# A change to a kernel

A Trainium2 kernel in Tile for eight cores. Each change is traced through the code before it is run; then its result is given, and at the end why.

## The inputs

From the reference program:

~~~python
kernel_name = 'mk_prb_d1_jaxref_r8_7be27f'
_drawn_inputs = setup_float32
def setup_float32(seed: int=0):
    np.random.seed(seed)
    _w = jnp.asarray
    def _L0_attn_setup():
        import jax, jax.numpy as jnp
        import numpy as np
        N, L, D_IN, H, HD, D_OUT = (4, 256, 128, 16, 64, 128)
        DIM = H * HD
        key = jax.random.key(0)
        ks = jax.random.split(key, 5)
        s_in = 1.0 / np.sqrt(D_IN)
        s_d = 1.0 / np.sqrt(DIM)
        return {'data': jax.random.normal(ks[0], (N, L, D_IN), jnp.float32), 'W_qkv': jax.random.uniform(ks[1], (D_IN, 3 * DIM), jnp.float32, -s_in, s_in), 'b_qkv': jax.random.uniform(ks[2], (3 * DIM,), jnp.float32, -s_in, s_in), 'W_out': jax.random.uniform(ks[3], (DIM, D_OUT), jnp.float32, -s_d, s_d), 'b_out': jax.random.uniform(ks[4], (D_OUT,), jnp.float32, -s_d, s_d)}
    _L0_attn_in = _L0_attn_setup()
    def _L0_ffn_setup():
        import jax, jax.numpy as jnp
        import numpy as np
        from jax import lax
        T, B, I, M, O = (32, 64, 128, 128, 128)
        def _xavier(key, shape):
            fan_out, fan_in = shape
            limit = float(np.sqrt(6.0 / (fan_in + fan_out)))
            return jax.random.uniform(key, shape, jnp.float32, -limit, limit)
        key = jax.random.key(0)
        ks = jax.random.split(key, 9)
        x = jax.random.normal(ks[0], (T, B, I), jnp.float32)
        return {'x': x, 'wf': _xavier(ks[1], (M, I)), 'uf': _xavier(ks[2], (M, M)), 'bf': jnp.zeros((M,), jnp.float32), 'wi': _xavier(ks[3], (M, I)), 'ui': _xavier(ks[4], (M, M)), 'bi': jnp.zeros((M,), jnp.float32), 'wc': _xavier(ks[5], (M, I)), 'uc': _xavier(ks[6], (M, M)), 'bc': jnp.zeros((M,), jnp.float32), 'wo': _xavier(ks[7], (O, I)), 'uo': _xavier(ks[8], (O, M)), 'bo': jnp.zeros((O,), jnp.float32), 'in_c': jnp.zeros((M,), jnp.float32)}
    _L0_ffn_in = _L0_ffn_setup()
    _d = {'L0_attn_data': _L0_attn_in['data'], 'L0_attn_W_qkv': _L0_attn_in['W_qkv'], 'L0_attn_b_qkv': _L0_attn_in['b_qkv'], 'L0_attn_W_out': _L0_attn_in['W_out'], 'L0_attn_b_out': _L0_attn_in['b_out'], 'L0_ffn_wf': _L0_ffn_in['wf'], 'L0_ffn_uf': _L0_ffn_in['uf'], 'L0_ffn_bf': _L0_ffn_in['bf'], 'L0_ffn_wi': _L0_ffn_in['wi'], 'L0_ffn_ui': _L0_ffn_in['ui'], 'L0_ffn_bi': _L0_ffn_in['bi'], 'L0_ffn_wc': _L0_ffn_in['wc'], 'L0_ffn_uc': _L0_ffn_in['uc'], 'L0_ffn_bc': _L0_ffn_in['bc'], 'L0_ffn_wo': _L0_ffn_in['wo'], 'L0_ffn_uo': _L0_ffn_in['uo'], 'L0_ffn_bo': _L0_ffn_in['bo'], 'L0_ffn_in_c': _L0_ffn_in['in_c']}
    _x0 = _d['L0_attn_data']
    _d['L0_attn_data'] = jax.random.normal(jax.random.fold_in(jax.random.key(0), 1), (8, 512, 128), dtype=_x0.dtype)
    del _x0
    return _d
def setup_float32(seed=0):
    import zlib
    import numpy as np
    out = dict(_drawn_inputs(seed))
    spreads = {'L0_ffn_bf': (0.0, 0.736),
     'L0_ffn_bi': (0.0, 0.698),
     'L0_ffn_bc': (0.0, 0.1),
     'L0_ffn_bo': (0.0, 0.1),
     'L0_ffn_in_c': (0.0, 0.8)}
    factors = {'L0_attn_W_qkv': 3.775, 'L0_attn_b_out': 3.666}
    for name, (base, spread) in spreads.items():
        noise = np.random.default_rng([zlib.crc32(name.encode()), seed]).standard_normal(out[name].shape)
        drawn = base * np.exp(spread * noise) if base else spread * noise
        out[name] = jnp.asarray(drawn.astype(out[name].dtype))
    for name, factor in factors.items():
        out[name] = (out[name] * factor).astype(out[name].dtype)
    return out
def setup_inputs():
    return {k: jnp.asarray(v).astype(jnp.bfloat16) for k, v in setup_float32(0).items()}
~~~

## The kernel

This version passes the check below.

~~~python
from contextlib import ExitStack
import concourse.bass as bass
from concourse import mybir
from concourse.masks import make_identity
from concourse.replica_groups import get_cc_xor_peer_info
AF = mybir.ActivationFunctionType
ALU = mybir.AluOpType
BF = mybir.dt.bfloat16
F32 = mybir.dt.float32
ET = mybir.EngineType
PSUM = bass.MemoryType.PSUM
ALL8 = [list(range(8))]
NP = 8
def input_shard_spec():
    return {"L0_attn_data": (("core_a", "core_b", "hbm"), None, None)}
def kernel(tc, ins, outs):
    nc = tc.nc
    full = lambda h: h[tuple(slice(None) for _ in h.shape)]
    ins = {k: full(v) for k, v in ins.items()}
    out = full(outs[0])
    with ExitStack() as es:
        cp = es.enter_context(tc.tile_pool(name="const", bufs=1))
        wp = es.enter_context(tc.tile_pool(name="work", bufs=2))
        ppool = es.enter_context(tc.tile_pool(name="pp", bufs=4))
        ps_s = es.enter_context(tc.tile_pool(name="ps_s", bufs=2, space=PSUM))
        ps_pv = es.enter_context(tc.tile_pool(name="ps_pv", bufs=1, space=PSUM))
        ps_y = es.enter_context(tc.tile_pool(name="ps_y", bufs=1, space=PSUM))
        ps_m = es.enter_context(tc.tile_pool(name="ps_m", bufs=2, space=PSUM))
        xl = cp.tile([128, 8, 64], BF, name="xl")
        call = cp.tile([128, 8, 64], BF, name="call")
        y_all = [cp.tile([128, 8, 2, 128], BF, name=f"yall{qh}") for qh in range(2)]
        cc = es.enter_context(
            tc.collective(
                replica_groups=ALL8, shared_outs=[xl[:], call[:], y_all[0][:], y_all[1][:]], sems=4
            )
        )
        es.enter_context(
            tc.manual_schedule(engines={ET.PE, ET.Activation, ET.DVE, ET.Pool, ET.SP})
        )
        x_sb = cp.tile([128, 4, 128], BF, name="x_sb")
        w_sb = cp.tile([128, 3072], BF, name="w_sb")
        wout = cp.tile([128, NP, 128], BF, name="wout")
        brow = cp.tile([128, 128], BF, name="brow")
        ffw = cp.tile([128, 8, 128], BF, name="ffw")
        erow = cp.tile([128, 5, 128], BF, name="erow")
        e0 = cp.tile([128, 2, 128], BF, name="e0")
        ident = cp.tile([128, 128], BF, name="ident")
        zz = cp.tile([128, 512], BF, name="zz")
        V = cp.tile([128, 4, 16, 65], BF, name="V")
        eps = cp.tile([128, 1], F32, name="eps")
        xsrc = ins["L0_attn_data"].flatten().rearrange("(p t d) -> p t d", p=128, t=4)
        W = ins["L0_attn_W_qkv"]
        nc.sync.dma_start(x_sb[:, 0:2], xsrc[:, 0:2])
        nc.sync.dma_start(x_sb[:, 2:4], xsrc[:, 2:4])
        w3 = w_sb[:].rearrange("p (k c) -> p k c", k=3)
        W3 = W.rearrange("p (k c) -> p k c", k=3)
        nc.scalar.dma_start(w3[:, :, 0:128], W3[:, :, 0:128])
        nc.vector.memset(zz[:], 0.0)
        nc.vector.memset(brow[:], 0.0)
        nc.vector.memset(eps[:], 1e-5)
        nc.vector.memset(e0[:], 0.0)
        nc.vector.memset(e0[0:1, 0, :], 1.0)
        nc.vector.memset(e0[0:1, 1, :], 0.5)
        nc.vector.memset(erow[:], 0.0)
        nc.vector.memset(V[:, :, :, 64:65], 1.0)
        make_identity(nc, ident[:])
        nc.scalar.preload_act_table(AF.Sqrt)
        nc.sync.dma_start(brow[0:24, :], ins["L0_attn_b_qkv"].rearrange("(r c) -> r c", r=24))
        nc.sync.dma_start(brow[24:25, :], ins["L0_ffn_in_c"].rearrange("(r c) -> r c", r=1))
        nc.sync.dma_start(w3[:, 1, 128:1024], W3[:, 1, 128:1024])
        nc.sync.dma_start(w3[:, 0, 128:1024], W3[:, 0, 128:1024])
        nc.sync.dma_start(w3[:, 2, 128:1024], W3[:, 2, 128:1024])
        for j, n in enumerate(["wf", "wc", "wi", "wo", "uf", "uc", "ui", "uo"]):
            nc.sync.dma_start(ffw[:, j, :], ins["L0_ffn_" + n])
        for j, n in enumerate(["L0_ffn_bf", "L0_ffn_bc", "L0_ffn_bi", "L0_ffn_bo", "L0_attn_b_out"]):
            nc.sync.dma_start(erow[0:1, j, :], ins[n].rearrange("(r c) -> r c", r=1))
        nc.sync.dma_start(wout[:], ins["L0_attn_W_out"].rearrange("(c p) o -> p c o", p=128))
        wq = lambda hp: w_sb[:, hp * 128 : hp * 128 + 128]
        wk = lambda hp: w_sb[:, 1024 + hp * 128 : 1024 + hp * 128 + 128]
        wv = lambda hp: w_sb[:, 2048 + hp * 128 : 2048 + hp * 128 + 128]
        mm = nc.tensor.matmul
        def warm(n, cols=512):
            wu = ps_m.tile([128, 512], F32, name="wu", tag="m")
            for j in range(n):
                mm(wu[:, 0:cols], zz[:, 0:128], zz[:, 0:cols], start=True, stop=True, skip_group_check=True)
        stats = cp.tile([128, 4, 6], F32, name="stats")
        mv = cp.tile([128, 4, 2], F32, name="mv")
        rstd = cp.tile([128, 4], F32, name="rstd")
        sd = cp.tile([128, 4], F32, name="sd")
        xn = cp.tile([128, 4, 128], BF, name="xn")
        xnT = cp.tile([128, 512], BF, name="xnT")
        def ln_stats(h):
            for t in (2 * h, 2 * h + 1):
                nc.vector.bn_stats(stats[:, t, :], x_sb[:, t, :])
            for t in (2 * h, 2 * h + 1):
                nc.vector.bn_aggr(mv[:, t, :], stats[:, t, :])
            sl = slice(2 * h, 2 * h + 2)
            nc.scalar.activation(sd[:, sl], mv[:, sl, 1], AF.Sqrt, bias=eps[:])
        def ln_apply(h):
            sl = slice(2 * h, 2 * h + 2)
            nc.vector.reciprocal(rstd[:, sl], sd[:, sl])
            for t in (2 * h, 2 * h + 1):
                nc.vector.tensor_scalar(
                    xn[:, t, :], x_sb[:, t, :], mv[:, t, 0:1], rstd[:, t : t + 1],
                    op0=ALU.subtract, op1=ALU.mult,
                )
        def ln_transpose(h):
            pt = ps_m.tile([128, 2, 128], BF, name="pt", tag="m")
            for j in range(2):
                nc.tensor.transpose(pt[:, j, :], xn[:, 2 * h + j, :], ident[:])
            nc.vector.tensor_copy(xnT[:, h * 256 : h * 256 + 256], pt[:].rearrange("p a b -> p (a b)"))
        bcol = cp.tile([128, 25], F32, name="bcol")
        KT = [cp.tile([128, 512], BF, name=f"kt{hp}") for hp in range(NP)]
        QT = [cp.tile([128, 512], BF, name=f"qt{hp}") for hp in range(NP)]
        def proj_k(hp):
            ps = ps_m.tile([128, 512], F32, name="pk", tag="m")
            mm(ps[:], wk(hp), xnT[:], start=True, stop=True)
            nc.vector.tensor_scalar(KT[hp][:], ps[:], bcol[:, 8 + hp : 9 + hp], None, op0=ALU.add)
        def proj_q(hp):
            ps = ps_m.tile([128, 512], F32, name="pq", tag="m")
            mm(ps[:], wq(hp), xnT[:], start=True, stop=True)
            nc.vector.tensor_scalar(QT[hp][:], ps[:], bcol[:, hp : hp + 1], None, op0=ALU.add)
        def proj_v(hp):
            ps = ps_m.tile([128, 4, 128], F32, name="pvv", tag="m")
            for t in range(4):
                mm(ps[:, t, :], xnT[:, t * 128 : (t + 1) * 128], wv(hp), start=t == 0, stop=t == 3, skip_group_check=True)
            nc.vector.tensor_copy(
                V[:, :, 2 * hp : 2 * hp + 2, 0:64], ps[:].rearrange("p t (h d) -> p t h d", h=2)
            )
        ffT = cp.tile([128, 8, 128], BF, name="ffT")
        def lstm_weights(half):
            p = ps_m.tile([128, 4, 128], BF, name="pw", tag="m")
            for j in range(4):
                nc.tensor.transpose(p[:, j, :], ffw[:, half * 4 + j, :], ident[:])
            nc.vector.tensor_scalar(
                ffT[:, half * 4 : half * 4 + 4 : 2, :], p[:, 0:4:2, :], 0.5, None, op0=ALU.mult
            )
            nc.vector.tensor_copy(ffT[:, half * 4 + 1 : half * 4 + 4 : 2, :], p[:, 1:4:2, :])
        st = [cp.tile([128, 4, 64], F32, name=f"st{i}") for i in range(2)]
        cbf = [cp.tile([128, 64], BF, name=f"cbf{i}") for i in range(2)]
        def lstm_init():
            nc.gpsimd.tensor_copy(st[0][:, 0, :], bcol[:, 24:25].to_broadcast([128, 64]))
            nc.gpsimd.tensor_copy(cbf[0][:], bcol[:, 24:25].to_broadcast([128, 64]))
        def lstm_gates(n):
            g = ps_m.tile([128, 3, 64], F32, name="g", tag="m")
            for j in range(3):
                mm(g[:, j, :], erow[:, j, :], e0[:, 0 if j == 1 else 1, 0:64], start=j == 0, stop=False, skip_group_check=True)
                mm(g[:, j, :], ffT[:, j, :], xl[:, n, :], start=False, stop=False, skip_group_check=True)
            for j in range(3):
                mm(g[:, j, :], ffT[:, 4 + j, :], cbf[n % 2][:], start=False, stop=j == 2, skip_group_check=True)
            return g
        def lstm_rest(n, g):
            s, s2 = st[n % 2], st[(n + 1) % 2]
            nc.scalar.activation(s[:, 1:4, :], g[:], AF.Tanh)
            nc.gpsimd.tensor_scalar(s[:, 1::2, :], s[:, 1::2, :], 0.5, 0.5, op0=ALU.mult, op1=ALU.add)
            m = wp.tile([128, 2, 64], F32, name="m")
            nc.gpsimd.tensor_tensor(m[:], s[:, 0::2, :], s[:, 1::2, :], op=ALU.mult)
            nc.gpsimd.tensor_tensor(cbf[(n + 1) % 2][:], m[:, 0, :], m[:, 1, :], op=ALU.add)
            if n < 7:
                nc.gpsimd.tensor_tensor(s2[:, 0, :], m[:, 0, :], m[:, 1, :], op=ALU.add)
        h_sb = cp.tile([128, 4, 128], F32, name="h_sb")
        def c_exchange():
            inc = cc.remote_dma_broadcast_einops(
                call[:], cbf[0][:], remote_sem=cc.sems[1], repeat="R p f -> S p R f"
            )
            cc.wait_inc(cc.sems[1], inc, acquire=[call[:]])
        def h_mm():
            ps = ps_m.tile([128, 4, 128], F32, name="hps", tag="m")
            cf = call[:].rearrange("p r f -> p (r f)")
            for t in range(4):
                sl = slice(t * 128, (t + 1) * 128)
                mm(ps[:, t, :], e0[:, 0, :], erow[:, 3, :], start=t == 0, stop=False, skip_group_check=True)
                mm(ps[:, t, :], xnT[:, sl], ffT[:, 3, :], start=False, stop=False, skip_group_check=True)
                mm(ps[:, t, :], cf[:, sl], ffT[:, 7, :], start=False, stop=t == 3, skip_group_check=True)
            return ps
        OT = cp.tile([128, NP, 512], BF, name="OT")
        yac = ps_y.tile([128, 4, 128], F32, name="yac")
        P = {}
        def qk(u, kp):
            hp, qh = u
            s = ps_s.tile([128, 2, 2, 256], F32, name="s")
            for k2 in range(2):
                kt = kp * 2 + k2
                for hd in range(2):
                    pr = slice(hd * 64, hd * 64 + 64)
                    mm(
                        s[:, hd, k2, :], KT[hp][pr, kt * 128 : (kt + 1) * 128],
                        QT[hp][pr, qh * 256 : qh * 256 + 256],
                        start=k2 == 0, stop=k2 == 1, skip_group_check=True,
                    )
            return s
        def exp(u, kp, s):
            p = ppool.tile([128, 2, 2, 256], BF, name="p")
            nc.scalar.activation(p[:], s[:], AF.Exp, scale=0.125)
            P[u, kp] = p
        def pv(u):
            hp, qh = u
            ps = ps_pv.tile([128, 2, 2, 65], F32, name="pvt")
            for kt in range(4):
                for qt in range(2):
                    for hd in range(2):
                        mm(
                            ps[:, qt, hd, :], P[u, kt // 2][:, hd, kt % 2, qt * 128 : (qt + 1) * 128],
                            V[:, kt, hp * 2 + hd, :], start=(kt == 0 and qt == 0 and hd == 0),
                            stop=(kt == 3 and qt == 1 and hd == 1), skip_group_check=True,
                        )
            return ps
        O = {}
        def norm(u, ps):
            rl = wp.tile([128, 2, 2, 1], F32, name="rl")
            nc.vector.reciprocal(rl[:], ps[:, :, :, 64:65])
            o = wp.tile([128, 2, 2, 64], BF, name="o")
            nc.vector.tensor_tensor(o[:], ps[:, :, :, 0:64], rl[:].to_broadcast([128, 2, 2, 64]), op=ALU.mult)
            O[u] = o
        def o_transpose(u):
            hp, qh = u
            pt = ps_m.tile([128, 2, 128], BF, name="pto", tag="m")
            for qt in range(2):
                nc.tensor.transpose(pt[:, qt, :], O[u][:, qt].rearrange("p h d -> p (h d)"), ident[:])
            nc.vector.tensor_scalar(
                OT[:, hp, qh * 256 : qh * 256 + 256], pt[:].rearrange("p a b -> p (a b)"),
                bcol[:, 16 + hp : 17 + hp], None, op0=ALU.add,
            )
        def y_init():
            for t in range(4):
                mm(yac[:, t, :], ident[:], x_sb[:, t, :], start=t == 0, stop=False, skip_group_check=True)
            for t in range(4):
                mm(yac[:, t, :], e0[:, 0, :], erow[:, 4, :], start=False, stop=False, skip_group_check=True)
        def y_part(u, last):
            hp, qh = u
            for qt in range(2):
                t = qh * 2 + qt
                mm(
                    yac[:, t, :], OT[:, hp, t * 128 : (t + 1) * 128], wout[:, hp, :],
                    start=False, stop=last and qt == 1, skip_group_check=True,
                )
        y_sb = [cp.tile([128, 2, 128], BF, name=f"y{qh}") for qh in range(2)]
        def finish(qh):
            sl = slice(qh * 2, qh * 2 + 2)
            nc.vector.tensor_tensor(y_sb[qh][:], yac[:, sl, :], h_sb[:, sl, :], op=ALU.add)
            recv = cc.sems[2 + qh]
            ydst = y_all[qh]
            for arm in tc.SwitchCoreId([ET.Pool], n=256):
                r = arm.logical % 8
                peer = get_cc_xor_peer_info(arm.logical, r, node_id_4=arm.node_id_4)
                cc.remote_dma(
                    ydst[:, r].rearrange("p a b -> p (a b)"), y_sb[qh][:].rearrange("p a b -> p (a b)"),
                    remote_sem=recv, pid=peer.peer_pid, routing_id=peer.peer_routing_id,
                    dma_engine_mask=peer.peer_dma_mask,
                )
                if r == 0:
                    masks = [
                        get_cc_xor_peer_info(arm.logical + j, j, node_id_4=arm.node_id_4).peer_dma_mask
                        for j in range(8)
                    ]
                    cc.wait_inc(recv, sum(bin(m).count("1") for m in masks), acquire=[ydst[:]])
        def store():
            pid = nc.sync.partition_id()
            with tc.If(pid == 0):
                for qh in range(2):
                    nc.sync.dma_start(
                        out.flatten().rearrange("(r p t o) -> p r t o", r=8, p=128, t=4)[:, :, qh * 2 : qh * 2 + 2, :],
                        y_all[qh][:],
                    )
        U = [(hp, qh) for hp in range(6) for qh in range(2)] + [(6, 0), (7, 0), (6, 1), (7, 1)]
        PIECES = {}
        for p in range(6):
            PIECES[2 * p] = [(proj_k, p + 1), (proj_q, p + 1)]
            PIECES[2 * p + 1] = [(proj_v, p + 1)]
        PIECES[11] = [(proj_v, 6), (proj_k, 7)]
        PIECES[12] = [(proj_q, 7), (proj_v, 7)]
        warm(9)
        ln_stats(0)
        ln_apply(0)
        ln_transpose(0)
        ln_stats(1)
        nc.scalar.preload_act_table(AF.Exp)
        ptb = ps_m.tile([128, 128], BF, name="ptb", tag="m")
        nc.tensor.transpose(ptb[:], brow[:], ident[:])
        nc.vector.tensor_copy(bcol[:], ptb[:, 0:25])
        ps0 = ps_m.tile([128, 2, 256], F32, name="ps0", tag="m")
        mm(ps0[:, 0, :], wk(0), xnT[:, 0:256], start=True, stop=False, skip_group_check=True)
        mm(ps0[:, 1, :], wq(0), xnT[:, 0:256], start=False, stop=True, skip_group_check=True)
        nc.vector.tensor_scalar(KT[0][:, 0:256], ps0[:, 0, :], bcol[:, 8:9], None, op0=ALU.add)
        nc.scalar.activation(QT[0][:, 0:256], ps0[:, 1, :], AF.Identity, bias=bcol[:, 0:1])
        ln_apply(1)
        ln_transpose(1)
        s00 = qk(U[0], 0)
        exp(U[0], 0, s00)
        inc = cc.remote_dma_broadcast_einops(
            xl[:], xnT[:].rearrange("p (s f) -> p s f", s=8), remote_sem=cc.sems[0],
            rearrange="R P S F -> S P R F",
        )
        cc.wait_inc(cc.sems[0], inc, acquire=[xl[:]])
        ps1 = ps_m.tile([128, 2, 256], F32, name="ps1", tag="m")
        mm(ps1[:, 0, :], wk(0), xnT[:, 256:512], start=True, stop=False, skip_group_check=True)
        mm(ps1[:, 1, :], wq(0), xnT[:, 256:512], start=False, stop=True, skip_group_check=True)
        nc.vector.tensor_scalar(KT[0][:, 256:512], ps1[:, 0, :], bcol[:, 8:9], None, op0=ALU.add)
        nc.vector.tensor_scalar(QT[0][:, 256:512], ps1[:, 1, :], bcol[:, 0:1], None, op0=ALU.add)
        s01 = qk(U[0], 1)
        exp(U[0], 1, s01)
        proj_v(0)
        lstm_init()
        n_u = len(U)
        step = 0
        hps = None
        for i in range(0, n_u + 2):
            if i > 0 and i < n_u:
                s0 = qk(U[i], 0)
                exp(U[i], 0, s0)
                s1 = qk(U[i], 1)
                if i >= 2 and step < 8:
                    g = lstm_gates(step)
                    lstm_rest(step, g)
                    step += 1
                    if step == 8:
                        c_exchange()
                if i == 12:
                    hps = h_mm()
                exp(U[i], 1, s1)
                if i == 12:
                    nc.scalar.activation(h_sb[:], hps[:], AF.Tanh)
            if i == 0:
                for half in range(2):
                    lstm_weights(half)
            if i == 1:
                y_init()
            if i >= 2:
                o_transpose(U[i - 2])
            for f, p in PIECES.get(i, ()):
                f(p)
            if 1 <= i <= n_u:
                norm(U[i - 1], pv(U[i - 1]))
            if i >= 2:
                y_part(U[i - 2], i - 2 == n_u - 1)
                if U[i - 2] == (7, 0):
                    finish(0)
                if U[i - 2] == (7, 1):
                    finish(1)
        store()
~~~

## The check

Each version is built for the chip and then run in the instruction-level simulator with its race detector on. The run must end, and the outputs must be finite and agree with the reference within bounds. A version can fail by a data race, a semaphore race, a deadlock, NaN or inf, wrong values, a read of memory that it has not written, or a refusal by the build. The simulator fills memory that was never written with NaN and refuses most reads of bytes that still belong to an earlier tile. Tile gives a tile its slot at its first write; tiles of one tag take their slots in the order in which the code first writes them, while other ready work may be reordered; a deadlock over slots is found when the kernel is built.

## Change 1, to the kernel above

~~~diff
--- before.py
+++ after.py
@@ -28,10 +28,10 @@
         ps_m = es.enter_context(tc.tile_pool(name="ps_m", bufs=2, space=PSUM))
         xl = cp.tile([128, 8, 64], BF, name="xl")
         call = cp.tile([128, 8, 64], BF, name="call")
-        y_all = [cp.tile([128, 8, 2, 128], BF, name=f"yall{qh}") for qh in range(2)]
+        y_all = [cp.tile([128 if j == 0 else 64, 8, 2, 128], BF, name=f"yall{j}") for j in range(3)]
         cc = es.enter_context(
             tc.collective(
-                replica_groups=ALL8, shared_outs=[xl[:], call[:], y_all[0][:], y_all[1][:]], sems=4
+                replica_groups=ALL8, shared_outs=[xl[:], call[:]] + [y[:] for y in y_all], sems=5
             )
         )
         es.enter_context(
@@ -48,67 +48,81 @@
         zz = cp.tile([128, 512], BF, name="zz")
         V = cp.tile([128, 4, 16, 65], BF, name="V")
         eps = cp.tile([128, 1], F32, name="eps")
-        xsrc = ins["L0_attn_data"].flatten().rearrange("(p t d) -> p t d", p=128, t=4)
+        X = ins["L0_attn_data"].flatten().rearrange("(l d) -> l d", d=128)
+        xhi = X[256:512, :].rearrange("(t p a) d -> a p t d", t=2, a=2)
         W = ins["L0_attn_W_qkv"]
-        nc.sync.dma_start(x_sb[:, 0:2], xsrc[:, 0:2])
-        nc.sync.dma_start(x_sb[:, 2:4], xsrc[:, 2:4])
         w3 = w_sb[:].rearrange("p (k c) -> p k c", k=3)
         W3 = W.rearrange("p (k c) -> p k c", k=3)
-        nc.scalar.dma_start(w3[:, :, 0:128], W3[:, :, 0:128])
+        gate_names = ["wf", "wc", "wi", "wo", "uf", "uc", "ui", "uo"]
+        nc.sync.dma_start(x_sb[:, 0:2], X[0:256, :].rearrange("(p t) d -> p t d", t=2))
+        nc.scalar.dma_start(x_sb[0:64, 2:4], xhi[0])
+        nc.gpsimd.dma_start(x_sb[64:128, 2:4], xhi[1])
+        nc.sync.dma_start(w3[:, :, 0:256], W3[:, :, 0:256])
+        nc.scalar.preload_act_table(AF.Sqrt)
         nc.vector.memset(zz[:], 0.0)
         nc.vector.memset(brow[:], 0.0)
         nc.vector.memset(eps[:], 1e-5)
+        make_identity(nc, ident[:])
         nc.vector.memset(e0[:], 0.0)
         nc.vector.memset(e0[0:1, 0, :], 1.0)
         nc.vector.memset(e0[0:1, 1, :], 0.5)
         nc.vector.memset(erow[:], 0.0)
-        nc.vector.memset(V[:, :, :, 64:65], 1.0)
-        make_identity(nc, ident[:])
-        nc.scalar.preload_act_table(AF.Sqrt)
+        nc.gpsimd.memset(V[:, :, :, 64:65], 1.0)
         nc.sync.dma_start(brow[0:24, :], ins["L0_attn_b_qkv"].rearrange("(r c) -> r c", r=24))
         nc.sync.dma_start(brow[24:25, :], ins["L0_ffn_in_c"].rearrange("(r c) -> r c", r=1))
-        nc.sync.dma_start(w3[:, 1, 128:1024], W3[:, 1, 128:1024])
-        nc.sync.dma_start(w3[:, 0, 128:1024], W3[:, 0, 128:1024])
-        nc.sync.dma_start(w3[:, 2, 128:1024], W3[:, 2, 128:1024])
-        for j, n in enumerate(["wf", "wc", "wi", "wo", "uf", "uc", "ui", "uo"]):
-            nc.sync.dma_start(ffw[:, j, :], ins["L0_ffn_" + n])
-        for j, n in enumerate(["L0_ffn_bf", "L0_ffn_bc", "L0_ffn_bi", "L0_ffn_bo", "L0_attn_b_out"]):
+        for j in (0, 1, 2):
+            nc.gpsimd.dma_start(ffw[:, j, :], ins["L0_ffn_" + gate_names[j]])
+        for j in (4, 5, 6, 3):
+            nc.sync.dma_start(ffw[:, j, :], ins["L0_ffn_" + gate_names[j]])
+        for j, n in enumerate(["L0_ffn_bf", "L0_ffn_bc", "L0_ffn_bi"]):
             nc.sync.dma_start(erow[0:1, j, :], ins[n].rearrange("(r c) -> r c", r=1))
+        for k in (2, 1, 0):
+            nc.sync.dma_start(w3[:, k, 256:1024], W3[:, k, 256:1024])
+        nc.sync.dma_start(erow[0:1, 4, :], ins["L0_attn_b_out"].rearrange("(r c) -> r c", r=1))
         nc.sync.dma_start(wout[:], ins["L0_attn_W_out"].rearrange("(c p) o -> p c o", p=128))
+        nc.sync.dma_start(ffw[:, 7, :], ins["L0_ffn_uo"])
+        nc.sync.dma_start(erow[0:1, 3, :], ins["L0_ffn_bo"].rearrange("(r c) -> r c", r=1))
         wq = lambda hp: w_sb[:, hp * 128 : hp * 128 + 128]
         wk = lambda hp: w_sb[:, 1024 + hp * 128 : 1024 + hp * 128 + 128]
         wv = lambda hp: w_sb[:, 2048 + hp * 128 : 2048 + hp * 128 + 128]
         mm = nc.tensor.matmul
+        yac = ps_y.tile([128, 4, 128], F32, name="yac")
+        XB = ps_pv.tile([128, 512], F32, name="xb")
+        pv_ps = XB[:, 0:260].rearrange("p (a b c) -> p a b c", a=2, b=2)
+        g_ps = XB[:, 260:452].rearrange("p (a b) -> p a b", a=3)
         def warm(n, cols=512):
-            wu = ps_m.tile([128, 512], F32, name="wu", tag="m")
             for j in range(n):
-                mm(wu[:, 0:cols], zz[:, 0:128], zz[:, 0:cols], start=True, stop=True, skip_group_check=True)
+                mm(yac[:].rearrange("p a b -> p (a b)")[:, 0:cols], zz[:, 0:128], zz[:, 0:cols],
+                   start=True, stop=True, skip_group_check=True)
         stats = cp.tile([128, 4, 6], F32, name="stats")
         mv = cp.tile([128, 4, 2], F32, name="mv")
         rstd = cp.tile([128, 4], F32, name="rstd")
         sd = cp.tile([128, 4], F32, name="sd")
         xn = cp.tile([128, 4, 128], BF, name="xn")
         xnT = cp.tile([128, 512], BF, name="xnT")
-        def ln_stats(h):
-            for t in (2 * h, 2 * h + 1):
+        def layer_norm():
+            for t in range(4):
                 nc.vector.bn_stats(stats[:, t, :], x_sb[:, t, :])
-            for t in (2 * h, 2 * h + 1):
+            for t in range(4):
                 nc.vector.bn_aggr(mv[:, t, :], stats[:, t, :])
-            sl = slice(2 * h, 2 * h + 2)
-            nc.scalar.activation(sd[:, sl], mv[:, sl, 1], AF.Sqrt, bias=eps[:])
-        def ln_apply(h):
-            sl = slice(2 * h, 2 * h + 2)
-            nc.vector.reciprocal(rstd[:, sl], sd[:, sl])
-            for t in (2 * h, 2 * h + 1):
-                nc.vector.tensor_scalar(
+            nc.scalar.activation(sd[:], mv[:, :, 1], AF.Sqrt, bias=eps[:])
+            nc.scalar.preload_act_table(AF.Exp)
+            nc.vector.reciprocal(rstd[:], sd[:])
+            for t, eng in ((0, nc.vector), (2, nc.gpsimd), (1, nc.vector), (3, nc.gpsimd)):
+                eng.tensor_scalar(
                     xn[:, t, :], x_sb[:, t, :], mv[:, t, 0:1], rstd[:, t : t + 1],
                     op0=ALU.subtract, op1=ALU.mult,
                 )
-        def ln_transpose(h):
-            pt = ps_m.tile([128, 2, 128], BF, name="pt", tag="m")
-            for j in range(2):
-                nc.tensor.transpose(pt[:, j, :], xn[:, 2 * h + j, :], ident[:])
-            nc.vector.tensor_copy(xnT[:, h * 256 : h * 256 + 256], pt[:].rearrange("p a b -> p (a b)"))
+            for h in range(2):
+                pt = ps_m.tile([128, 2, 128], BF, name="pt", tag="m")
+                for j in range(2):
+                    nc.tensor.transpose(pt[:, j, :], xn[:, 2 * h + j, :], ident[:])
+                dst, src = xnT[:, h * 256 : h * 256 + 256], pt[:].rearrange("p a b -> p (a b)")
+                if h == 0:
+                    nc.vector.tensor_copy(dst, src)
+                else:
+                    nc.scalar.copy(dst, src)
+                warm(1)
         bcol = cp.tile([128, 25], F32, name="bcol")
         KT = [cp.tile([128, 512], BF, name=f"kt{hp}") for hp in range(NP)]
         QT = [cp.tile([128, 512], BF, name=f"qt{hp}") for hp in range(NP)]
@@ -119,6 +133,9 @@
         def proj_q(hp):
             ps = ps_m.tile([128, 512], F32, name="pq", tag="m")
             mm(ps[:], wq(hp), xnT[:], start=True, stop=True)
+            if hp == 0:
+                nc.scalar.activation(QT[hp][:], ps[:], AF.Identity, bias=bcol[:, hp : hp + 1])
+                return
             nc.vector.tensor_scalar(QT[hp][:], ps[:], bcol[:, hp : hp + 1], None, op0=ALU.add)
         def proj_v(hp):
             ps = ps_m.tile([128, 4, 128], F32, name="pvv", tag="m")
@@ -142,7 +159,7 @@
             nc.gpsimd.tensor_copy(st[0][:, 0, :], bcol[:, 24:25].to_broadcast([128, 64]))
             nc.gpsimd.tensor_copy(cbf[0][:], bcol[:, 24:25].to_broadcast([128, 64]))
         def lstm_gates(n):
-            g = ps_m.tile([128, 3, 64], F32, name="g", tag="m")
+            g = g_ps
             for j in range(3):
                 mm(g[:, j, :], erow[:, j, :], e0[:, 0 if j == 1 else 1, 0:64], start=j == 0, stop=False, skip_group_check=True)
                 mm(g[:, j, :], ffT[:, j, :], xl[:, n, :], start=False, stop=False, skip_group_check=True)
@@ -151,14 +168,14 @@
             return g
         def lstm_rest(n, g):
             s, s2 = st[n % 2], st[(n + 1) % 2]
-            nc.scalar.activation(s[:, 1:4, :], g[:], AF.Tanh)
+            nc.scalar.activation(s[:, 1:4, :], g, AF.Tanh)
             nc.gpsimd.tensor_scalar(s[:, 1::2, :], s[:, 1::2, :], 0.5, 0.5, op0=ALU.mult, op1=ALU.add)
             m = wp.tile([128, 2, 64], F32, name="m")
             nc.gpsimd.tensor_tensor(m[:], s[:, 0::2, :], s[:, 1::2, :], op=ALU.mult)
             nc.gpsimd.tensor_tensor(cbf[(n + 1) % 2][:], m[:, 0, :], m[:, 1, :], op=ALU.add)
             if n < 7:
                 nc.gpsimd.tensor_tensor(s2[:, 0, :], m[:, 0, :], m[:, 1, :], op=ALU.add)
-        h_sb = cp.tile([128, 4, 128], F32, name="h_sb")
+        h_sb = cp.tile([128, 4, 128], BF, name="h_sb")
         def c_exchange():
             inc = cc.remote_dma_broadcast_einops(
                 call[:], cbf[0][:], remote_sem=cc.sems[1], repeat="R p f -> S p R f"
@@ -173,52 +190,62 @@
                 mm(ps[:, t, :], xnT[:, sl], ffT[:, 3, :], start=False, stop=False, skip_group_check=True)
                 mm(ps[:, t, :], cf[:, sl], ffT[:, 7, :], start=False, stop=t == 3, skip_group_check=True)
             return ps
+        def h_add():
+            for t in range(4):
+                mm(yac[:, t, :], ident[:], h_sb[:, t, :], start=False, stop=False, skip_group_check=True)
         OT = cp.tile([128, NP, 512], BF, name="OT")
-        yac = ps_y.tile([128, 4, 128], F32, name="yac")
         P = {}
-        def qk(u, kp):
-            hp, qh = u
-            s = ps_s.tile([128, 2, 2, 256], F32, name="s")
-            for k2 in range(2):
-                kt = kp * 2 + k2
+        def s_tiles(u):
+            nt = u[2]
+            nk = 4 // nt
+            return nk, 128 * nt, 4 // nk
+        def qk(u, j):
+            hp, t0, _ = u
+            nk, nq, _ = s_tiles(u)
+            s = ps_s.tile([128, 2, nk, nq], F32, name="s")
+            for k in range(nk):
+                kt = j * nk + k
                 for hd in range(2):
                     pr = slice(hd * 64, hd * 64 + 64)
                     mm(
-                        s[:, hd, k2, :], KT[hp][pr, kt * 128 : (kt + 1) * 128],
-                        QT[hp][pr, qh * 256 : qh * 256 + 256],
-                        start=k2 == 0, stop=k2 == 1, skip_group_check=True,
+                        s[:, hd, k, :], KT[hp][pr, kt * 128 : (kt + 1) * 128],
+                        QT[hp][pr, t0 * 128 : t0 * 128 + nq],
+                        start=k == 0, stop=k == nk - 1, skip_group_check=True,
                     )
             return s
-        def exp(u, kp, s):
-            p = ppool.tile([128, 2, 2, 256], BF, name="p")
+        def exp(u, j, s):
+            nk, nq, _ = s_tiles(u)
+            p = ppool.tile([128, 2, nk, nq], BF, name="p")
             nc.scalar.activation(p[:], s[:], AF.Exp, scale=0.125)
-            P[u, kp] = p
+            P[u, j] = p
         def pv(u):
-            hp, qh = u
-            ps = ps_pv.tile([128, 2, 2, 65], F32, name="pvt")
+            hp, t0, nt = u
+            nk, _, _ = s_tiles(u)
             for kt in range(4):
-                for qt in range(2):
+                for qt in range(nt):
                     for hd in range(2):
                         mm(
-                            ps[:, qt, hd, :], P[u, kt // 2][:, hd, kt % 2, qt * 128 : (qt + 1) * 128],
+                            pv_ps[:, qt, hd, :], P[u, kt // nk][:, hd, kt % nk, qt * 128 : (qt + 1) * 128],
                             V[:, kt, hp * 2 + hd, :], start=(kt == 0 and qt == 0 and hd == 0),
-                            stop=(kt == 3 and qt == 1 and hd == 1), skip_group_check=True,
+                            stop=(kt == 3 and qt == nt - 1 and hd == 1), skip_group_check=True,
                         )
-            return ps
         O = {}
-        def norm(u, ps):
+        def norm(u):
+            nt = u[2]
             rl = wp.tile([128, 2, 2, 1], F32, name="rl")
-            nc.vector.reciprocal(rl[:], ps[:, :, :, 64:65])
+            nc.vector.reciprocal(rl[:, 0:nt], pv_ps[:, 0:nt, :, 64:65])
             o = wp.tile([128, 2, 2, 64], BF, name="o")
-            nc.vector.tensor_tensor(o[:], ps[:, :, :, 0:64], rl[:].to_broadcast([128, 2, 2, 64]), op=ALU.mult)
+            nc.vector.tensor_tensor(
+                o[:, 0:nt], pv_ps[:, 0:nt, :, 0:64], rl[:, 0:nt].to_broadcast([128, nt, 2, 64]), op=ALU.mult
+            )
             O[u] = o
         def o_transpose(u):
-            hp, qh = u
+            hp, t0, nt = u
             pt = ps_m.tile([128, 2, 128], BF, name="pto", tag="m")
-            for qt in range(2):
+            for qt in range(nt):
                 nc.tensor.transpose(pt[:, qt, :], O[u][:, qt].rearrange("p h d -> p (h d)"), ident[:])
             nc.vector.tensor_scalar(
-                OT[:, hp, qh * 256 : qh * 256 + 256], pt[:].rearrange("p a b -> p (a b)"),
+                OT[:, hp, t0 * 128 : (t0 + nt) * 128], pt[:, 0:nt].rearrange("p a b -> p (a b)"),
                 bcol[:, 16 + hp : 17 + hp], None, op0=ALU.add,
             )
         def y_init():
@@ -226,101 +253,102 @@
                 mm(yac[:, t, :], ident[:], x_sb[:, t, :], start=t == 0, stop=False, skip_group_check=True)
             for t in range(4):
                 mm(yac[:, t, :], e0[:, 0, :], erow[:, 4, :], start=False, stop=False, skip_group_check=True)
-        def y_part(u, last):
-            hp, qh = u
-            for qt in range(2):
-                t = qh * 2 + qt
+        def y_part(u):
+            hp, t0, nt = u
+            for t in range(t0, t0 + nt):
                 mm(
                     yac[:, t, :], OT[:, hp, t * 128 : (t + 1) * 128], wout[:, hp, :],
-                    start=False, stop=last and qt == 1, skip_group_check=True,
+                    start=False, stop=hp == NP - 1, skip_group_check=True,
                 )
-        y_sb = [cp.tile([128, 2, 128], BF, name=f"y{qh}") for qh in range(2)]
-        def finish(qh):
-            sl = slice(qh * 2, qh * 2 + 2)
-            nc.vector.tensor_tensor(y_sb[qh][:], yac[:, sl, :], h_sb[:, sl, :], op=ALU.add)
-            recv = cc.sems[2 + qh]
-            ydst = y_all[qh]
+        y_sb = [cp.tile([128, 2 if j == 0 else 1, 128], BF, name=f"y{j}") for j in range(3)]
+        def finish(j):
+            t0, nt = ((0, 2), (2, 1), (3, 1))[j]
+            nc.vector.tensor_copy(y_sb[j][:], yac[:, t0 : t0 + nt, :])
+            recv = cc.sems[2 + j]
+            ydst = y_all[j]
+            if j == 0:
+                moves = [(lambda r: ydst[:, r].rearrange("p a b -> p (a b)"), y_sb[j][:].rearrange("p a b -> p (a b)"))]
+            else:
+                moves = [
+                    (lambda r, a=a: ydst[:, r, a, :], y_sb[j][a * 64 : a * 64 + 64, 0, :]) for a in range(2)
+                ]
             for arm in tc.SwitchCoreId([ET.Pool], n=256):
                 r = arm.logical % 8
                 peer = get_cc_xor_peer_info(arm.logical, r, node_id_4=arm.node_id_4)
-                cc.remote_dma(
-                    ydst[:, r].rearrange("p a b -> p (a b)"), y_sb[qh][:].rearrange("p a b -> p (a b)"),
-                    remote_sem=recv, pid=peer.peer_pid, routing_id=peer.peer_routing_id,
-                    dma_engine_mask=peer.peer_dma_mask,
-                )
+                for dst, src in moves:
+                    cc.remote_dma(
+                        dst(r), src, remote_sem=recv, pid=peer.peer_pid,
+                        routing_id=peer.peer_routing_id, dma_engine_mask=peer.peer_dma_mask,
+                    )
                 if r == 0:
                     masks = [
-                        get_cc_xor_peer_info(arm.logical + j, j, node_id_4=arm.node_id_4).peer_dma_mask
-                        for j in range(8)
+                        get_cc_xor_peer_info(arm.logical + q, q, node_id_4=arm.node_id_4).peer_dma_mask
+                        for q in range(8)
                     ]
-                    cc.wait_inc(recv, sum(bin(m).count("1") for m in masks), acquire=[ydst[:]])
+                    cc.wait_inc(
+                        recv, len(moves) * sum(bin(m).count("1") for m in masks), acquire=[ydst[:]]
+                    )
         def store():
             pid = nc.sync.partition_id()
             with tc.If(pid == 0):
-                for qh in range(2):
+                for j, (lo, n) in enumerate(((0, 256), (256, 128), (384, 128))):
                     nc.sync.dma_start(
-                        out.flatten().rearrange("(r p t o) -> p r t o", r=8, p=128, t=4)[:, :, qh * 2 : qh * 2 + 2, :],
-                        y_all[qh][:],
+                        out[:, lo : lo + n, :].rearrange("r (p a) o -> p r a o", a=2), y_all[j][:]
                     )
-        U = [(hp, qh) for hp in range(6) for qh in range(2)] + [(6, 0), (7, 0), (6, 1), (7, 1)]
-        PIECES = {}
-        for p in range(6):
-            PIECES[2 * p] = [(proj_k, p + 1), (proj_q, p + 1)]
-            PIECES[2 * p + 1] = [(proj_v, p + 1)]
-        PIECES[11] = [(proj_v, 6), (proj_k, 7)]
-        PIECES[12] = [(proj_q, 7), (proj_v, 7)]
+        U = [(hp, t0, 2) for hp in range(5) for t0 in (0, 2)]
+        U += [(5, 0, 2), (6, 0, 2), (7, 0, 2), (5, 2, 2), (6, 2, 2), (7, 2, 1), (7, 3, 1)]
+        n_u = len(U)
+        PIECES = {
+            1: [(proj_v, 1), (proj_k, 2)],
+            2: [(proj_q, 2)],
+            3: [(proj_v, 2), (proj_k, 3)],
+            4: [(proj_q, 3)],
+            5: [(proj_v, 3), (proj_k, 4)],
+            6: [(proj_q, 4), (proj_v, 4)],
+            7: [(proj_k, 5)],
+            8: [(proj_q, 5), (proj_v, 5)],
+            9: [(proj_k, 6), (proj_q, 6)],
+            10: [(proj_v, 6), (proj_k, 7)],
+            11: [(proj_q, 7)],
+            12: [(proj_v, 7)],
+        }
+        FIRST_STEP, H_SLOT = 2, 12
         warm(9)
-        ln_stats(0)
-        ln_apply(0)
-        ln_transpose(0)
-        ln_stats(1)
-        nc.scalar.preload_act_table(AF.Exp)
+        layer_norm()
         ptb = ps_m.tile([128, 128], BF, name="ptb", tag="m")
         nc.tensor.transpose(ptb[:], brow[:], ident[:])
         nc.vector.tensor_copy(bcol[:], ptb[:, 0:25])
-        ps0 = ps_m.tile([128, 2, 256], F32, name="ps0", tag="m")
-        mm(ps0[:, 0, :], wk(0), xnT[:, 0:256], start=True, stop=False, skip_group_check=True)
-        mm(ps0[:, 1, :], wq(0), xnT[:, 0:256], start=False, stop=True, skip_group_check=True)
-        nc.vector.tensor_scalar(KT[0][:, 0:256], ps0[:, 0, :], bcol[:, 8:9], None, op0=ALU.add)
-        nc.scalar.activation(QT[0][:, 0:256], ps0[:, 1, :], AF.Identity, bias=bcol[:, 0:1])
-        ln_apply(1)
-        ln_transpose(1)
-        s00 = qk(U[0], 0)
-        exp(U[0], 0, s00)
+        proj_q(0)
+        proj_k(0)
         inc = cc.remote_dma_broadcast_einops(
             xl[:], xnT[:].rearrange("p (s f) -> p s f", s=8), remote_sem=cc.sems[0],
             rearrange="R P S F -> S P R F",
         )
         cc.wait_inc(cc.sems[0], inc, acquire=[xl[:]])
-        ps1 = ps_m.tile([128, 2, 256], F32, name="ps1", tag="m")
-        mm(ps1[:, 0, :], wk(0), xnT[:, 256:512], start=True, stop=False, skip_group_check=True)
-        mm(ps1[:, 1, :], wq(0), xnT[:, 256:512], start=False, stop=True, skip_group_check=True)
-        nc.vector.tensor_scalar(KT[0][:, 256:512], ps1[:, 0, :], bcol[:, 8:9], None, op0=ALU.add)
-        nc.vector.tensor_scalar(QT[0][:, 256:512], ps1[:, 1, :], bcol[:, 0:1], None, op0=ALU.add)
-        s01 = qk(U[0], 1)
-        exp(U[0], 1, s01)
-        proj_v(0)
         lstm_init()
-        n_u = len(U)
+        warm(2)
         step = 0
-        hps = None
         for i in range(0, n_u + 2):
-            if i > 0 and i < n_u:
-                s0 = qk(U[i], 0)
-                exp(U[i], 0, s0)
-                s1 = qk(U[i], 1)
-                if i >= 2 and step < 8:
-                    g = lstm_gates(step)
-                    lstm_rest(step, g)
+            if i < n_u:
+                sts = [qk(U[i], j) for j in range(s_tiles(U[i])[2])]
+                exp(U[i], 0, sts[0])
+                if i >= FIRST_STEP and step < 8:
+                    lstm_gates(step)
+                    lstm_rest(step, g_ps)
                     step += 1
                     if step == 8:
                         c_exchange()
-                if i == 12:
+                if len(sts) == 2:
+                    exp(U[i], 1, sts[1])
+                if i == H_SLOT:
                     hps = h_mm()
-                exp(U[i], 1, s1)
-                if i == 12:
                     nc.scalar.activation(h_sb[:], hps[:], AF.Tanh)
+                if i == H_SLOT + 1:
+                    h_add()
             if i == 0:
+                proj_v(0)
+                proj_k(1)
+                proj_q(1)
                 for half in range(2):
                     lstm_weights(half)
             if i == 1:
@@ -330,11 +358,10 @@
             for f, p in PIECES.get(i, ()):
                 f(p)
             if 1 <= i <= n_u:
-                norm(U[i - 1], pv(U[i - 1]))
+                pv(U[i - 1])
+                norm(U[i - 1])
             if i >= 2:
-                y_part(U[i - 2], i - 2 == n_u - 1)
-                if U[i - 2] == (7, 0):
-                    finish(0)
-                if U[i - 2] == (7, 1):
-                    finish(1)
+                y_part(U[i - 2])
+                if U[i - 2][0] == NP - 1:
+                    finish((0, None, 1, 2)[U[i - 2][1]])
         store()
~~~

### Trace

**Step 1. Hunks, in order.**
- `y_all`: three tiles, [128,8,2,128] and two of [64,8,2,128]; `sems=5`.
- Loads: new row map for `x_sb`, DMAs spread over SP, ACT and Pool; `V` ones on Pool; `w3`, `ffw`, `erow` reordered.
- `yac` moves up; `XB` is one 2 KiB bank holding `pv_ps` (columns 0–259) and `g_ps` (260–451); `warm` writes `yac`.
- `layer_norm` replaces the halves; Pool makes two `xn` tiles, ACT one copy.
- `proj_q(0)` evicts on ACT.
- `h_sb` becomes BF and is added by `h_add` into `yac`.
- `u` becomes (hp, t0, nt); `s` and `p` take shape [128,2,nk,nq].
- `finish(j)`: three sends, two moves for j=1,2; `store` is remapped.
- `U` has 17 units; `PIECES` is a new table; the main loop is reordered.

**Step 2. Is the row map consistent between load and store?**
`X[0:256, :].rearrange("(p t) d -> p t d", t=2)` puts row 2p+t at `x_sb[p, t]`. `"(t p a) d -> a p t d"` with t=2, a=2 gives p=64, so `x_sb[a*64+p, 2+t]` holds row 256+128t+2p+a. The two loads cover partitions 0–63 and 64–127.

At the end `y_all[0][p, r, a]` receives `y_sb[0][p, a]`, and `"r (p a) o -> p r a o"` sends it to row 2p+a. For j=1, `ydst[:, r, a, :]` takes `y_sb[1][a*64 : a*64+64, 0, :]`, stored at 256+2p+a; j=2 gives 384+2p+a. These are the loaded rows. Each move for j=1 and j=2 is [64,128] to [64,128], and partition shifts are made by DMA.

Attention is indifferent to key order, and K, V and Q all use the same `xnT` columns. For the LSTM, column c is block c//64 on every core, and `call` reads back as `"p r f -> p (r f)"`, the same order. Values agree.

**Step 3. Are all constants written before use?**
`ffw` indices 0,1,2 come on Pool, 4,5,6,3 and 7 on SP: all eight. `erow` rows 0,1,2,4,3 all arrive, after the memset that Tile orders. `w3` has columns 0:256, then 256:1024 for k=2,1,0: complete. `V[..., 64:65]` is written by Pool and columns 0:64 by `proj_v`. `zz`, `ident` and `eps` are written before use in code order.

**Step 4. New operands and engines.**
Pool's `tensor_scalar` reads `x_sb`, `mv` and `rstd`, all SBUF; both pointer scalars are F32. `nc.scalar.copy(dst, src)` reads BF PSUM and writes SBUF; the Trainium skill's PSUM page allows ScalarE reads of any dtype there. `h_add` multiplies BF by BF. `norm` has one PSUM tensor input and one SBUF input. No Pool instruction touches PSUM: `lstm_rest` reads `g` on ACT.

**Step 5. PSUM space and slots.**
`s` is 2·nk·nq F32: 2·2·256 or 2·4·128, both 4096 bytes, two banks; two slots make four. `XB` one, `yac` one, `ps_m` two: eight in all. For nt=1, `s[:, hd]` is still exactly one bank, so `start=k == 0` opens each bank once, and the row tiles hd=0 and hd=1 write different banks.

Could slots deadlock? At i, `qk(U[i],0)` and `qk(U[i],1)` take slots whose `exp` readers stand in iteration i−1. `p` has four slots: U[i−1] and U[i] live together; `exp(U[i],0)` reuses a U[i−2] slot, last read by `pv(U[i-2])` in iteration i−1. Each `ps_m` tile is evicted before the second next is written. At i=12 `h_mm` precedes its Tanh directly. Every release lies earlier in code than the write that needs it, so no cycle forms.

**Step 6. Can the two groups in `XB` spoil each other's bits?**
`start` clears a whole bank. At i=2 `lstm_gates(0)` issues nine matmuls in a row: start at j=0, then j=1 and j=2 find clear bits and overwrite, then accumulate. Afterwards `pv(U[1])` issues its 16 matmuls: the start clears the bank, and the first touch of each other column block overwrites. Matmuls complete in program order and neither group is open when the other starts. At i=15, `pv(U[14])` ends; at i=16 `pv(U[15])` with nt=1 runs kt 0..3, hd 0..1, stopping at qt=0, hd=1, writing only qt 0, and `norm` reads `0:nt`.

Clearing leaves `g` data in place. Collision: Tanh on ACT reads `g_ps`, then PE writes `pv_ps` in that bank, then DVE reads it in `norm`, then PE writes the next gates. Both views are of one tile `XB`, and Tile serialises same-bank accesses of two engines within a tensor. That chain also separates ACT from DVE. It costs time only.

**Step 7. `yac` as a scratch for `warm`.**
`warm(9)`, two `warm(1)` and `warm(2)` all precede i=1, where `y_init` issues `start=t == 0` and overwrites all four column blocks. Nothing reads `yac` between. From then on every write is `start=False`: bits stay set, so `h_add` and `y_part` accumulate. Early `stop=hp == NP - 1` on tiles 0 and 1 has no effect on bits, as the PSUM page states for `last_mm`.

**Step 8. Run the unit table.**
hp=1 enters at i=2: `proj_k(1)`, `proj_q(1)` at i=0; `proj_v(1)` at i=1, `pv(U[2])` at i=3. hp=2 at i=4: k at 1, q at 2, v at 3. hp=3 at 6: 3, 4, 5. hp=4 at 8: 5, 6, 6. hp=5 at 10: 7, 8, 8. hp=6 at 11: 9, 9, v at 10. hp=7 at 12: k at 10, q at 11; v at 12, with `pv(U[12])` at 13. All in time. `proj_v(0)` at i=0 precedes `pv(U[0])` at i=1.

LSTM steps 0..7 run at i=2..9, `c_exchange` at 9, `h_mm` at 12, `h_add` at 13. `lstm_weights` runs at i=0.

**Step 9. Do the finishes see full sums?**
U[12]=(7,0,2) reaches `y_part` at i=14; hp 0..7 with t0=0 are U indices 0,2,4,6,8,10,11,12, all done, and `h_add` was at 13. U[15]=(7,2,1) at i=17 calls `finish(1)`: t=2 has hp 0..4, 5 and 6 (U[13], U[14]) and 7. U[16]=(7,3,1) at i=18 calls `finish(2)`. The tuple `(0, None, 1, 2)` maps t0 0,2,3 properly.

**Step 10. Semaphores.**
Indices 0,1,2,3,4 fit `sems=5`, one receive semaphore per finish. For j=1 each core sends two DMAs to `recv`; core 0 waits for `len(moves)` times the mask sum, the whole total, so no partial count can pass. The body of `remote_dma` is unseen; the count follows its mask as in j=0. `wait_inc` acquires `ydst`, which `store` then reads on SP.

**Step 11. Weighing.**
No fault was met. The riskiest new access is the shared bank `XB`, closed by contiguous groups with `start=j == 0` and `start=(kt == 0 and qt == 0 and hd == 0)` on an in-order PE, and by same-bank tracking inside one tile. The remaining doubt is the builder's handling of 64-partition remote moves and of the rounding of `h_sb` to BF, which is small beside a BF output. The forecast is a pass.

Verdict before the run: it passes the check (chance of passing: 83 in 100).

### Result

The version passed the check.

## Why change 1 passed

A near version read memory that it had not written, or went out of bounds:

~~~text
concourse.bass_interp.WorkerFailure: Worker process crashed during simulation: 1 (exit code 1)
Worker 1 raised RuntimeError: Attempt to read data for sbuf tensor yall0_117 (id: 8) accessed memory that's uninitialized
~~~

From that version to this one:

~~~diff
--- before.py
+++ after.py
@@ -363,5 +363,5 @@
             if i >= 2:
                 y_part(U[i - 2])
-                if U[i - 2] in ((7, 0, 2), (7, 2, 1), (7, 3, 1)):
-                    finish((7, 0, 2) == U[i - 2] and 0 or U[i - 2][1] - 1)
+                if U[i - 2][0] == NP - 1:
+                    finish((0, None, 1, 2)[U[i - 2][1]])
         store()
~~~

The easiest place to break is the choice of `finish` index, because a unit that ends an output block must map to its own tile. The rule comes from the code: `store()` reads `y_all[0]`, `y_all[1]` and `y_all[2]`, so `finish` must run once for each of 0, 1 and 2.

Here `U[i - 2][0] == NP - 1` holds for exactly (7,0,2), (7,2,1) and (7,3,1), and `(0, None, 1, 2)[U[i - 2][1]]` gives 0, 1, 2.

The near version computed `(7, 0, 2) == U[i - 2] and 0 or U[i - 2][1] - 1`. For (7,0,2), `True and 0` is 0, which is false in Python, so the `or` yields 0 − 1 = −1. `finish(-1)` builds without complaint: it takes `y_all[-1]`, the third tile, and `cc.sems[1]`. The other two units gave 1 and 2, so nothing ever wrote `y_all[0]`. The message names `yall0_117` as uninitialized, which is that tile read by `store()`.

With the index right, the count holds too: `wait_inc` itself executes nothing, but `acquire=[ydst[:]]` makes the read in `store()` wait for the full total. In `XB`, each group opens with one `start` and closes before the other begins.

On a chip. No chip run of this version is shown, and a pass in the simulator leaves that open.

The trace in hindsight. The forecast was right. Step 9 decided it: "The tuple `(0, None, 1, 2)` maps t0 0,2,3 properly". Step 5 is false at the last unit. "`exp(U[i],0)` reuses a U[i−2] slot": 30 `p` tiles precede U[15], so U[16] has the 32nd and reuses the 28th, the second of U[13], three units back. Likewise "`exp` readers stand in iteration i−1": U[16]'s `s` reuses the second slot of U[14], read at i=14. Both readers still come earlier, so no cycle follows. Step 10 rested on the unprinted body of `remote_dma`; the pass settles in the simulator the 64-partition moves and the BF `h_sb`, the doubts left in step 11.

To carry over. When a change picks a buffer by an expression over loop tuples, evaluate it for every case: `x and 0 or y` always yields `y`, and a negative Python index selects another tile without an error.
